# Skipping the embedding gather for out-of-range ids: prefilled row buffers, a bounds-checked indirect DMA, and a new fill semaphore between ScalarE and the Pool queue

A Trainium2 kernel in raw Bass, reviewed for correctness before it was run.

## The reference

~~~python
import numpy as np
import jax
import jax.numpy as jnp
def _softmax(x, axis=-1):
    return jax.nn.softmax(x, axis=axis)
def _gelu(x):
    return jax.nn.gelu(x, approximate=True)
def _silu(x):
    return jax.nn.silu(x)
def _sigmoid(x):
    return jax.nn.sigmoid(x)
def _layernorm(x, axis=-1, eps=1e-05):
    m = jnp.mean(x, axis=axis, keepdims=True)
    v = jnp.var(x, axis=axis, keepdims=True)
    return (x - m) / jnp.sqrt(v + eps)
def _scatter_add(tgt, idx, src, axis=0):
    return tgt.at[idx].add(src)
def _segment_sum(src, seg, n):
    return jax.ops.segment_sum(src, seg, n)
kernel_name = 'mk_rec_standalone_d1_rec_r8_72999e'
def setup_inputs(seed: int=0):
    np.random.seed(seed)
    _w = jnp.asarray
    def _rec_inputs():
        import jax
        import jax.numpy as jnp
        _rk = jax.random.key(seed)
        r_ids = jnp.stack([jax.random.randint(jax.random.fold_in(jax.random.fold_in(_rk, 1), 0), (2048,), 449, 999945, jnp.int32), jax.random.randint(jax.random.fold_in(jax.random.fold_in(_rk, 1), 1), (2048,), 18, 999839, jnp.int32), jax.random.randint(jax.random.fold_in(jax.random.fold_in(_rk, 1), 2), (2048,), 611, 999903, jnp.int32), jax.random.randint(jax.random.fold_in(jax.random.fold_in(_rk, 1), 3), (2048,), 200, 999716, jnp.int32), jax.random.randint(jax.random.fold_in(jax.random.fold_in(_rk, 1), 4), (2048,), 1, 999701, jnp.int32), jax.random.randint(jax.random.fold_in(jax.random.fold_in(_rk, 1), 5), (2048,), 64, 999919, jnp.int32), jax.random.randint(jax.random.fold_in(jax.random.fold_in(_rk, 1), 6), (2048,), 28, 999409, jnp.int32), jax.random.randint(jax.random.fold_in(jax.random.fold_in(_rk, 1), 7), (2048,), 49, 999881, jnp.int32), jax.random.randint(jax.random.fold_in(jax.random.fold_in(_rk, 1), 8), (2048,), 81, 999921, jnp.int32), jax.random.randint(jax.random.fold_in(jax.random.fold_in(_rk, 1), 9), (2048,), 341, 999959, jnp.int32), jax.random.randint(jax.random.fold_in(jax.random.fold_in(_rk, 1), 10), (2048,), 145, 999885, jnp.int32), jax.random.randint(jax.random.fold_in(jax.random.fold_in(_rk, 1), 11), (2048,), 1564, 999830, jnp.int32), jax.random.randint(jax.random.fold_in(jax.random.fold_in(_rk, 1), 12), (2048,), 427, 999549, jnp.int32), jax.random.randint(jax.random.fold_in(jax.random.fold_in(_rk, 1), 13), (2048,), 331, 999050, jnp.int32), jax.random.randint(jax.random.fold_in(jax.random.fold_in(_rk, 1), 14), (2048,), 3, 999906, jnp.int32), jax.random.randint(jax.random.fold_in(jax.random.fold_in(_rk, 1), 15), (2048,), 62, 999689, jnp.int32), jax.random.randint(jax.random.fold_in(jax.random.fold_in(_rk, 1), 16), (2048,), 30, 999653, jnp.int32), jax.random.randint(jax.random.fold_in(jax.random.fold_in(_rk, 1), 17), (2048,), 574, 999883, jnp.int32), jax.random.randint(jax.random.fold_in(jax.random.fold_in(_rk, 1), 18), (2048,), 275, 999449, jnp.int32), jax.random.randint(jax.random.fold_in(jax.random.fold_in(_rk, 1), 19), (2048,), 6, 999437, jnp.int32), jax.random.randint(jax.random.fold_in(jax.random.fold_in(_rk, 1), 20), (2048,), 171, 999767, jnp.int32), jax.random.randint(jax.random.fold_in(jax.random.fold_in(_rk, 1), 21), (2048,), 782, 999991, jnp.int32), jax.random.randint(jax.random.fold_in(jax.random.fold_in(_rk, 1), 22), (2048,), 11, 999726, jnp.int32), jax.random.randint(jax.random.fold_in(jax.random.fold_in(_rk, 1), 23), (2048,), 276, 999500, jnp.int32), jax.random.randint(jax.random.fold_in(jax.random.fold_in(_rk, 1), 24), (2048,), 29, 999909, jnp.int32), jax.random.randint(jax.random.fold_in(jax.random.fold_in(_rk, 1), 25), (2048,), 42, 124982, jnp.int32)], axis=1)
        return r_ids
    r_ids = _rec_inputs()
    def _L0_rec_setup():
        import jax, jax.numpy as jnp
        import numpy as np
        B, F, E, H = (512, 26, 64, 125000)
        D = F * E
        key = jax.random.key(seed)
        ks = jax.random.split(key, 12)
        s = 0.02
        return {'ids': jax.random.randint(ks[0], (B, F), 0, H), 'emb': jax.random.normal(ks[1], (H, E), jnp.float32) * s, 'cross_w': jax.random.normal(ks[2], (3, D), jnp.float32) * s, 'cross_b': jnp.zeros((3, D), jnp.float32), 'w1': jax.random.normal(ks[3], (D, 1024), jnp.float32) * s, 'b1': jnp.zeros((1024,), jnp.float32), 'w2': jax.random.normal(ks[4], (1024, 512), jnp.float32) * s, 'b2': jnp.zeros((512,), jnp.float32), 'w3': jax.random.normal(ks[5], (512, 256), jnp.float32) * s, 'b3': jnp.zeros((256,), jnp.float32), 'out_w': jax.random.normal(ks[6], (D + 256, 1), jnp.float32) * s, 'out_b': jnp.zeros((), jnp.float32)}
    _L0_rec_all = _L0_rec_setup()
    _L0_rec_in = {k: v for k, v in _L0_rec_all.items() if k in ('emb', 'cross_w', 'cross_b', 'w1', 'b1', 'w2', 'b2', 'w3', 'b3', 'out_w', 'out_b')}
    del _L0_rec_all
    return {'r_ids': r_ids, 'L0_rec_emb': _L0_rec_in['emb'], 'L0_rec_cross_w': _L0_rec_in['cross_w'], 'L0_rec_cross_b': _L0_rec_in['cross_b'], 'L0_rec_w1': _L0_rec_in['w1'], 'L0_rec_b1': _L0_rec_in['b1'], 'L0_rec_w2': _L0_rec_in['w2'], 'L0_rec_b2': _L0_rec_in['b2'], 'L0_rec_w3': _L0_rec_in['w3'], 'L0_rec_b3': _L0_rec_in['b3'], 'L0_rec_out_w': _L0_rec_in['out_w'], 'L0_rec_out_b': _L0_rec_in['out_b']}
def reference(r_ids, L0_rec_emb, L0_rec_cross_w, L0_rec_cross_b, L0_rec_w1, L0_rec_b1, L0_rec_w2, L0_rec_b2, L0_rec_w3, L0_rec_b3, L0_rec_out_w, L0_rec_out_b):
    import jax
    import jax.numpy as jnp
    def _L0_rec_ref(ids, emb, cross_w, cross_b, w1, b1, w2, b2, w3, b3, out_w, out_b):
        import jax, jax.numpy as jnp
        import numpy as np
        B, F, E, H = (512, 26, 64, 125000)
        D = F * E
        x0 = emb[ids].reshape(ids.shape[0], -1)
        x = x0
        for i in range(cross_w.shape[0]):
            s = x @ cross_w[i]
            x = x0 * s[:, None] + cross_b[i] + x
        h = jax.nn.relu(x0 @ w1 + b1)
        h = jax.nn.relu(h @ w2 + b2)
        h = jax.nn.relu(h @ w3 + b3)
        logit = jnp.concatenate([x, h], axis=1) @ out_w + out_b
        return jax.nn.sigmoid(logit)
    y = _L0_rec_ref(r_ids, L0_rec_emb, L0_rec_cross_w, L0_rec_cross_b, L0_rec_w1, L0_rec_b1, L0_rec_w2, L0_rec_b2, L0_rec_w3, L0_rec_b3, L0_rec_out_w, L0_rec_out_b)
    return y
_drawn_inputs = setup_inputs
def setup_inputs(seed=0):
    import zlib
    import numpy as np
    out = dict(_drawn_inputs(seed))
    spreads = {'L0_rec_cross_b': (0.0, 0.8),
     'L0_rec_b1': (0.0, 0.8),
     'L0_rec_b2': (0.0, 0.8),
     'L0_rec_b3': (0.0, 0.494)}
    factors = {'L0_rec_emb': 8.0,
     'L0_rec_cross_w': 8.0,
     'L0_rec_w1': 8.0,
     'L0_rec_w2': 8.0,
     'L0_rec_w3': 8.0}
    for name, (base, spread) in spreads.items():
        noise = np.random.default_rng([zlib.crc32(name.encode()), seed]).standard_normal(out[name].shape)
        drawn = base * np.exp(spread * noise) if base else spread * noise
        out[name] = jnp.asarray(drawn.astype(out[name].dtype))
    for name, factor in factors.items():
        out[name] = (out[name] * factor).astype(out[name].dtype)
    return out
~~~

## The kernel before

This version passed the check below.

~~~python
import concourse.bass as bass
from concourse import mybir
from contextlib import ExitStack
def dcn_ranker_kernel(nc, r_ids, emb, cross_w, cross_b, w1, b1, w2, b2, w3, b3, out_w, out_b, out):
    F32 = mybir.dt.float32
    F32R = mybir.dt.float32r
    I32 = mybir.dt.int32
    ALU = mybir.AluOpType
    ACT = mybir.ActivationFunctionType
    P = 128
    B, F = r_ids.shape
    H, E = emb.shape
    D = F * E
    N1, N2, N3 = w1.shape[1], w2.shape[1], w3.shape[1]
    CROSS = cross_w.shape[0]
    TILES = B // P
    K1, K2, K3 = D // P, N1 // P, N2 // P
    VECS = CROSS + 1
    W1C = N1 + VECS
    FPK = P // E
    SIZES = [4, 4, 3, 2]
    NG = len(SIZES)
    GROUPS = [list(range(sum(SIZES[:g]), sum(SIZES[:g + 1]))) for g in range(NG)]
    assert sum(SIZES) == K1
    NF = [len(g) * FPK for g in GROUPS]
    F0 = [g[0] * FPK for g in GROUPS]
    cut = -(-W1C // 3)
    cut += cut % 2
    PIECES = [(0, cut), (cut, W1C - (W1C - cut) // 2), (W1C - (W1C - cut) // 2, W1C)]
    assert all((b - a) % 2 == 0 and 256 <= b - a <= 512 for a, b in PIECES)
    HB = N1 // P // 2
    assert N1 % P == 0 and N2 == 4 * P and N3 <= 512 and NG % 2 == 0 and HB * P <= 512
    STAGE = N1
    W2K, W3K = STAGE // N2, STAGE // N3
    LOADS = [("w1", k, 1) for k in range(K1)]
    LOADS += [("w2", k, W2K) for k in range(0, K2, W2K)]
    LOADS += [("w3", k, W3K) for k in range(0, K3, W3K)]
    SLOTS = 4
    W2_SPLIT = K1 + K2 // W2K
    SLOT = [n % SLOTS for n in range(K1)] + [2 + i % 2 for i in range(len(LOADS) - K1)]
    BEFORE = [max((m for m in range(n) if SLOT[m] == SLOT[n]), default=None) for n in range(len(LOADS))]
    USE = [sum(SLOT[m] == SLOT[n] for m in range(n + 1)) for n in range(len(LOADS))]
    SPLITS = [range(0, 7), range(7, 12), range(12, 16), range(16, len(LOADS))]
    assert all(GROUPS[g][-1] < SPLITS[g].stop for g in range(NG))
    ctx = ExitStack()
    with ctx:
        def sb(name, shape, dt=F32):
            return ctx.enter_context(nc.sbuf_tensor(name, shape, dt))
        def pb(name):
            return ctx.enter_context(nc.psum_tensor(name, [P, 512], F32))
        def sem(name):
            return ctx.enter_context(nc.semaphore(name))
        w1_hi, w1_lo = sb("w1_hi", [P, K1, W1C], F32R), sb("w1_lo", [P, K1, W1C], F32R)
        w2_hi, w2_lo = sb("w2_hi", [P, K2, N2], F32R), sb("w2_lo", [P, K2, N2], F32R)
        w3_hi, w3_lo = sb("w3_hi", [P, K3, N3], F32R), sb("w3_lo", [P, K3, N3], F32R)
        stage = sb("stage", [P, SLOTS, STAGE])
        h1, h2, h3 = stage[:, 2, :], stage[:, 3, 0:N2], stage[:, 3, N2:N2 + N3]
        b1_rows, b2_rows, b3_rows = sb("b1_rows", [P, N1]), sb("b2_rows", [P, N2]), sb("b3_rows", [P, N3])
        out_w_rows = sb("out_w_rows", [P, N3])
        out_b_rows = sb("out_b_rows", [P, 1])
        x_raw = sb("x_raw", [P, D])
        assert 2 * STAGE >= D
        x_buf = [x_raw[:, :], stage[:, 0:2, :].rearrange("p s c -> p (s c)")]
        xT_hi, xT_lo = sb("xT_hi", [P, K1, P], F32R), sb("xT_lo", [P, K1, P], F32R)
        h1T_hi, h1T_lo = sb("h1T_hi", [P, K2, P], F32R), sb("h1T_lo", [P, K2, P], F32R)
        h2T_hi, h2T_lo = sb("h2T_hi", [P, K3, P], F32R), sb("h2T_lo", [P, K3, P], F32R)
        ids = sb("ids", [P, TILES * F], I32)
        idx = sb("idx", [P, TILES * F], I32)
        assert D - 2 * TILES * F >= NF[0] * E
        clamped, wrap = x_raw[:, D - TILES * F:D], x_raw[:, D - 2 * TILES * F:D - TILES * F]
        VR = (2 * CROSS + 1) * K1
        vec_rows = sb("vec_rows", [VR, P])
        vec_cols = sb("vec_cols", [P, VR])
        identity = sb("identity", [P, P])
        ones = sb("ones", [P, P])
        bias_sums = sb("bias_sums", [P, CROSS, K1])
        products = sb("products", [P, K1])
        sums, partials = sb("sums", [P, CROSS]), sb("partials", [P, CROSS])
        consts = sb("consts", [P, CROSS])
        dots = sb("dots", [P, TILES, VECS])
        h3_dots = sb("h3_dots", [P, TILES])
        scale = sb("scale", [P, TILES])
        term = sb("term", [P, TILES])
        logits = sb("logits", [P, TILES])
        result = sb("result", [P, TILES])
        table = sb("table", [P, 1])
        l1_bank = [pb(f"l1_bank{i}") for i in range(3)]
        l2_bank = pb("l2_bank")
        x_bank = [pb(f"x_bank{i}") for i in range(2)]
        h_bank = [pb(f"h_bank{i}") for i in range(2)]
        l3_bank = h_bank[1]
        ids_loaded = sem("ids_loaded")
        vecs_loaded = sem("vecs_loaded")
        rows_loaded = sem("rows_loaded")
        stage_loaded = [sem(f"stage_loaded{i}") for i in range(SLOTS)]
        hi_split = sem("hi_split")
        weights_split = sem("weights_split")
        identity_set = sem("identity_set")
        ones_set = sem("ones_set")
        vecs_transposed = sem("vecs_transposed")
        vec_cols_ready = sem("vec_cols_ready")
        cross_hi_ready = sem("cross_hi_ready")
        cross_ready = sem("cross_ready")
        partials_ready = sem("partials_ready")
        consts_summed = sem("consts_summed")
        consts_ready = sem("consts_ready")
        gathered = [[sem(f"gathered{b}_{g}") for g in range(NG)] for b in range(2)]
        idx_ready = sem("idx_ready")
        x_transposed = sem("x_transposed")
        xT_hi_ready = sem("xT_hi_ready")
        xT_ready = sem("xT_ready")
        l1_done = sem("l1_done")
        h1_ready = sem("h1_ready")
        h1_transposed = sem("h1_transposed")
        h1T_hi_ready = sem("h1T_hi_ready")
        h1T_ready = sem("h1T_ready")
        l2_done = sem("l2_done")
        h2_ready = sem("h2_ready")
        h2_transposed = sem("h2_transposed")
        h2T_hi_ready = sem("h2T_hi_ready")
        h2T_ready = sem("h2T_ready")
        l3_done = sem("l3_done")
        h3_ready = sem("h3_ready")
        h3_read = sem("h3_read")
        chained = sem("chained")
        logits_ready = sem("logits_ready")
        result_ready = sem("result_ready")
        stored = sem("stored")
        block = ctx.enter_context(nc.Block())
        @block.sync
        def _(sync):
            sync.dma_start(ids[:, :], r_ids.rearrange("(p t) f -> p (t f)", p=P)).then_inc(ids_loaded, 16)
            for n, (name, k, m) in enumerate(LOADS):
                if BEFORE[n] is not None:
                    sync.wait_ge(weights_split, BEFORE[n] + 1)
                src = {"w1": w1, "w2": w2, "w3": w3}[name][k * P:(k + m) * P, :]
                dst = stage[:, SLOT[n], :]
                if m > 1:
                    src = src.rearrange("(m p) c -> p m c", m=m)
                    dst = dst.rearrange("p (m c) -> p m c", m=m)
                sync.dma_start(dst, src).then_inc(stage_loaded[SLOT[n]], 16)
                if n == K1 - 1:
                    for rows, vec in ((b1_rows, b1), (b2_rows, b2), (b3_rows, b3), (out_w_rows, out_w[D:D + N3, 0]), (out_b_rows, out_b)):
                        sync.dma_start(rows[:, :], vec.rearrange("(o n) -> o n", o=1).broadcast_to([P, rows.shape[1]])).then_inc(rows_loaded, 16)
            sync.wait_ge(result_ready, 1)
            sync.dma_start(out[:, 0].rearrange("(p t) -> p t", p=P), result[:, :]).then_inc(stored, 16)
            sync.wait_ge(stored, 16)
        @block.gpsimd
        def _(pool):
            pool.memset(identity[:, :], 0.0).then_inc(identity_set, 1)
            pool.wait_ge(identity_set, 1)
            pool.affine_select(out=identity[:, :], in_=identity[:, :], compare_op=ALU.not_equal, fill=1.0,
                               base=0, pattern=[[-1, P]], channel_multiplier=1).then_inc(identity_set, 1)
            pool.memset(ones[:, :], 1.0).then_inc(ones_set, 1)
            for t in range(TILES):
                for g in range(NG):
                    if t == 0:
                        pool.wait_ge(idx_ready, 1 if g == 0 else 2)
                    elif t == 1:
                        pool.wait_ge(weights_split, K1)
                    else:
                        pool.wait_ge(x_transposed, NG * (t - 2) + g + 1)
                    for f in range(F0[g], F0[g] + NF[g]):
                        pool.indirect_dma_start(
                            out=x_buf[t % 2][:, f * E:(f + 1) * E], out_offset=None, in_=emb,
                            in_offset=bass.IndirectOffsetOnAxis(ap=idx[:, t * F + f:t * F + f + 1], axis=0),
                        ).then_inc(gathered[t % 2][g], 16)
        @block.scalar
        def _(act):
            act.dma_start(vec_rows[0:CROSS * K1, :], cross_w.rearrange("v (k p) -> (v k) p", p=P)).then_inc(vecs_loaded, 16)
            act.dma_start(vec_rows[CROSS * K1:VECS * K1, :],
                          out_w[0:D, 0].rearrange("(k p) -> k p", p=P)).then_inc(vecs_loaded, 16)
            act.dma_start(vec_rows[VECS * K1:VR, :], cross_b.rearrange("v (k p) -> (v k) p", p=P)).then_inc(vecs_loaded, 16)
            act.wait_ge(ones_set, 1)
            act.activation(table[:, :], ones[:, 0:1], ACT.Sigmoid)
            def split_hi(n):
                name, k, m = LOADS[n]
                act.wait_ge(stage_loaded[SLOT[n]], 16 * USE[n])
                dst = {"w1": w1_hi, "w2": w2_hi, "w3": w3_hi}[name][:, k:k + m, 0:STAGE // m]
                src = stage[:, SLOT[n], :].rearrange("p (m c) -> p m c", m=m)
                act.activation(dst, src, ACT.Copy).then_inc(hi_split, 1)
            def x_hi(t, g):
                act.wait_ge(x_transposed, NG * t + g + 1)
                ks, n = GROUPS[g], len(GROUPS[g])
                act.activation(xT_hi[:, ks[0]:ks[0] + n, :].rearrange("p k b -> p (k b)"),
                               x_bank[g % 2][:, 0:n * P], ACT.Copy).then_inc(xT_hi_ready, 1)
            def h1_hi(t):
                for half in range(2):
                    act.wait_ge(h1_transposed, 2 * t + half + 1)
                    act.activation(h1T_hi[:, half * HB:(half + 1) * HB, :].rearrange("p k b -> p (k b)"),
                                   h_bank[half][:, 0:HB * P], ACT.Relu).then_inc(h1T_hi_ready, 1)
            def h2_hi(t):
                act.wait_ge(h2_transposed, t + 1)
                act.activation(h2T_hi[:, :, :].rearrange("p k b -> p (k b)"), h_bank[0][:, 0:K3 * P],
                               ACT.Relu).then_inc(h2T_hi_ready, 1)
            def first_step():
                for g in range(NG):
                    for n in SPLITS[g]:
                        split_hi(n)
                    x_hi(0, g)
                h1_hi(0)
                x_hi(1, 0)
            def step(t, h2_of=None):
                x_hi(t, 1)
                if h2_of is not None:
                    h2_hi(h2_of)
                x_hi(t, 2)
                x_hi(t, 3)
                x_hi(t + 1, 0)
                h1_hi(t)
            def last_step(t):
                x_hi(t, 1)
                h2_hi(t - 2)
                x_hi(t, 2)
                x_hi(t, 3)
                h2_hi(t - 1)
                h1_hi(t)
                h2_hi(t)
            act.wait_ge(vecs_transposed, 1)
            act.activation(vec_cols[:, :], h_bank[0][:, 0:VR], ACT.Copy).then_inc(vec_cols_ready, 1)
            act.wait_ge(vec_cols_ready, 1)
            act.activation(w1_hi[:, :, N1:W1C], vec_cols[:, 0:VECS * K1].rearrange("p (v k) -> p k v", v=VECS),
                           ACT.Copy).then_inc(cross_hi_ready, 1)
            first_step()
            step(1)
            for t in range(2, TILES - 1):
                step(t, h2_of=t - 2)
            last_step(TILES - 1)
            act.wait_ge(logits_ready, 1)
            act.activation(result[:, :], logits[:, :], ACT.Sigmoid).then_inc(result_ready, 1)
        @block.vector
        def _(dve):
            links = [0]
            def link(instruction):
                links[0] += 1
                instruction.then_inc(chained, 1)
                dve.wait_ge(chained, links[0])
            def split_lo(n):
                name, k, m = LOADS[n]
                dve.wait_ge(hi_split, n + 1)
                hi, lo = {"w1": (w1_hi, w1_lo), "w2": (w2_hi, w2_lo), "w3": (w3_hi, w3_lo)}[name]
                src = stage[:, SLOT[n], :].rearrange("p (m c) -> p m c", m=m)
                dve.tensor_tensor(lo[:, k:k + m, 0:STAGE // m], src, hi[:, k:k + m, 0:STAGE // m].bitcast(F32),
                                  ALU.subtract).then_inc(weights_split, 1)
            def x_lo(t, g):
                dve.wait_ge(xT_hi_ready, NG * t + g + 1)
                ks, n = GROUPS[g], len(GROUPS[g])
                dve.tensor_tensor(xT_lo[:, ks[0]:ks[0] + n, :].rearrange("p k b -> p (k b)"), x_bank[g % 2][:, 0:n * P],
                                  xT_hi[:, ks[0]:ks[0] + n, :].rearrange("p k b -> p (k b)").bitcast(F32),
                                  ALU.subtract).then_inc(xT_ready, 1)
            def relu_lo(bank, cols, hi, lo, done):
                dve.scalar_tensor_tensor(out=lo, in0=bank[:, 0:cols], scalar=0.0, in1=hi.bitcast(F32),
                                         op0=ALU.max, op1=ALU.subtract).then_inc(done, 1)
            def l1_out(t):
                dve.wait_ge(l1_done, t + 1)
                for (a, b), bank in zip(PIECES, l1_bank):
                    e = min(b, N1)
                    dve.tensor_tensor(h1[:, a:e], bank[:, 0:e - a], b1_rows[:, a:e], ALU.add)
                a = PIECES[-1][0]
                dve.tensor_copy(dots[:, t, :],
                                l1_bank[-1][:, N1 - a:W1C - a]).then_inc(h1_ready, 1)
            def l2_out(t):
                dve.wait_ge(l2_done, t + 1)
                dve.tensor_tensor(h2[:, :], l2_bank[:, 0:N2], b2_rows[:, :], ALU.add).then_inc(h2_ready, 1)
            def l3_out(t):
                dve.wait_ge(l3_done, t + 1)
                dve.tensor_tensor(h3[:, :], l3_bank[:, 0:N3], b3_rows[:, :], ALU.add).then_inc(h3_ready, 1)
                dve.wait_ge(h3_ready, t + 1)
                dve.scalar_tensor_tensor(out=h3[:, :], in0=h3[:, :], scalar=0.0, in1=out_w_rows[:, :], op0=ALU.max,
                                         op1=ALU.mult, accum_out=h3_dots[:, t:t + 1]).then_inc(h3_read, 1)
            def h1_lo(t):
                for half in range(2):
                    dve.wait_ge(h1T_hi_ready, 2 * t + half + 1)
                    part = slice(half * HB, (half + 1) * HB)
                    relu_lo(h_bank[half], HB * P, h1T_hi[:, part, :].rearrange("p k b -> p (k b)"),
                            h1T_lo[:, part, :].rearrange("p k b -> p (k b)"), h1T_ready)
            def h2_lo(t):
                dve.wait_ge(h2T_hi_ready, t + 1)
                relu_lo(h_bank[0], K3 * P, h2T_hi[:, :, :].rearrange("p k b -> p (k b)"),
                        h2T_lo[:, :, :].rearrange("p k b -> p (k b)"), h2T_ready)
            def cross_consts():
                b = vec_cols[:, VECS * K1:VR].rearrange("p (v k) -> p v k", v=CROSS)
                link(dve.tensor_copy(bias_sums[:, 0, :], b[:, 0, :]))
                for i in range(1, CROSS):
                    link(dve.tensor_tensor(bias_sums[:, i, :], bias_sums[:, i - 1, :], b[:, i, :], ALU.add))
                for i in range(CROSS):
                    link(dve.tensor_tensor_reduce(out=products[:, :], in0=bias_sums[:, i, :],
                                                  in1=vec_cols[:, (i + 1) * K1:(i + 2) * K1], scale=1.0, scalar=0.0,
                                                  op0=ALU.mult, op1=ALU.add, accum_out=sums[:, i:i + 1]))
                dve.tensor_copy(partials[:, :], sums[:, :]).then_inc(partials_ready, 1)
            def cross_logits():
                dve.wait_ge(consts_ready, 1)
                dve.wait_ge(h1_ready, TILES)
                link(dve.tensor_scalar(scale[:, :], dots[:, :, 0], 1.0, None, ALU.add))
                for i in range(1, CROSS):
                    link(dve.tensor_tensor(term[:, :], scale[:, :], dots[:, :, i], ALU.mult))
                    link(dve.scalar_tensor_tensor(out=scale[:, :], in0=term[:, :], scalar=consts[:, i - 1:i],
                                                  in1=scale[:, :], op0=ALU.add, op1=ALU.add))
                link(dve.tensor_tensor(scale[:, :], scale[:, :], dots[:, :, CROSS], ALU.mult))
                link(dve.tensor_scalar(term[:, :], scale[:, :], consts[:, CROSS - 1:CROSS], out_b_rows[:, 0:1], ALU.add, ALU.add))
            def first_step():
                for g in range(NG):
                    for n in SPLITS[g]:
                        split_lo(n)
                    if g == 0:
                        cross_consts()
                    x_lo(0, g)
                dve.wait_ge(consts_summed, 1)
                dve.tensor_copy(consts[:, :], h_bank[1][:, 0:CROSS]).then_inc(consts_ready, 1)
                dve.wait_ge(rows_loaded, 5 * 16)
                dve.wait_ge(weights_split, len(LOADS))
                l1_out(0)
                h1_lo(0)
                x_lo(1, 0)
                l2_out(0)
            def step(t, behind=True):
                x_lo(t, 1)
                if behind:
                    h2_lo(t - 2)
                x_lo(t, 2)
                if behind:
                    l3_out(t - 2)
                x_lo(t, 3)
                l1_out(t)
                x_lo(t + 1, 0)
                if behind:
                    l2_out(t - 1)
                h1_lo(t)
            def last_step(t):
                x_lo(t, 1)
                h2_lo(t - 2)
                x_lo(t, 2)
                l3_out(t - 2)
                l2_out(t - 1)
                x_lo(t, 3)
                h2_lo(t - 1)
                l1_out(t)
                l3_out(t - 1)
                h1_lo(t)
                cross_logits()
                l2_out(t)
                h2_lo(t)
                l3_out(t)
            def to_indices(a, b):
                c, w = clamped[:, a:b], wrap[:, a:b]
                link(dve.tensor_scalar(c, ids[:, a:b], float(-H), float(H - 1), ALU.max, ALU.min))
                link(dve.tensor_scalar(w, c, 0.0, float(H), ALU.is_lt, ALU.mult))
                link(dve.tensor_tensor(idx[:, a:b], c, w, ALU.add))
                dve.sem_inc(idx_ready, 1)
            dve.wait_ge(ids_loaded, 16)
            to_indices(0, F)
            to_indices(F, TILES * F)
            dve.wait_ge(cross_hi_ready, 1)
            dve.tensor_tensor(w1_lo[:, :, N1:W1C], vec_cols[:, 0:VECS * K1].rearrange("p (v k) -> p k v", v=VECS),
                              w1_hi[:, :, N1:W1C].bitcast(F32), ALU.subtract).then_inc(cross_ready, 1)
            T = TILES - 1
            first_step()
            step(1, behind=False)
            for t in range(2, T):
                step(t)
            last_step(T)
            dve.wait_ge(h3_read, TILES)
            dve.tensor_tensor(logits[:, :], term[:, :], h3_dots[:, :], ALU.add).then_inc(logits_ready, 1)
        @block.tensor
        def _(pe):
            def three_passes(bank_of, hi, lo, w_hi, w_lo, k, last_k):
                for n, (x, w) in enumerate(((hi, w_hi), (hi, w_lo), (lo, w_hi))):
                    for bank, a, b in bank_of:
                        done = pe.matmul(bank[:, 0:b - a], x[:, k, :], w[:, k, a:b],
                                         start=(k == 0 and n == 0), stop=(k == last_k and n == 2))
                return done
            def transpose_x(t, g):
                if NG * t + g >= 2:
                    pe.wait_ge(xT_ready, NG * t + g - 1)
                pe.wait_ge(gathered[t % 2][g], 16 * NF[g] * (t // 2 + 1))
                for i, k in enumerate(GROUPS[g]):
                    done = pe.transpose(x_bank[g % 2][:, i * P:(i + 1) * P], x_buf[t % 2][:, k * P:(k + 1) * P], identity[:, :])
                done.then_inc(x_transposed, 1)
            def l1(t, g, part=slice(None), first=False):
                ks = GROUPS[g][part]
                if ks[0] == 0 and t > 0:
                    pe.wait_ge(h1_ready, t)
                pe.wait_ge(xT_ready, NG * t + g + 1)
                for k in ks:
                    if first:
                        pe.wait_ge(weights_split, k + 1)
                    done = three_passes([(l1_bank[i], a, b) for i, (a, b) in enumerate(PIECES)],
                                        xT_hi, xT_lo, w1_hi, w1_lo, k, K1 - 1)
                if ks[-1] == K1 - 1:
                    done.then_inc(l1_done, 1)
            def transpose_h1(t, l3s_read=None):
                pe.wait_ge(h1_ready, t + 1)
                for half in range(2):
                    if half == 1 and l3s_read is not None:
                        pe.wait_ge(h3_ready, l3s_read)
                    for i in range(HB):
                        k = half * HB + i
                        done = pe.transpose(h_bank[half][:, i * P:(i + 1) * P], h1[:, k * P:(k + 1) * P], identity[:, :])
                    done.then_inc(h1_transposed, 1)
            def l2(t, ks):
                pe.wait_ge(h1T_ready, 2 * t + 1 + ks[-1] // HB)
                for k in ks:
                    done = three_passes([(l2_bank, 0, N2)], h1T_hi, h1T_lo, w2_hi, w2_lo, k, K2 - 1)
                if ks[-1] == K2 - 1:
                    done.then_inc(l2_done, 1)
            def transpose_h2(t, bank_read=None):
                pe.wait_ge(h2_ready, t + 1)
                if bank_read is not None:
                    pe.wait_ge(h1T_ready, bank_read)
                for i in range(K3):
                    done = pe.transpose(h_bank[0][:, i * P:(i + 1) * P], h2[:, i * P:(i + 1) * P], identity[:, :])
                done.then_inc(h2_transposed, 1)
            def l3(t):
                pe.wait_ge(h2T_ready, t + 1)
                for k in range(K3):
                    done = three_passes([(l3_bank, 0, N3)], h2T_hi, h2T_lo, w3_hi, w3_lo, k, K3 - 1)
                done.then_inc(l3_done, 1)
            BODY, LAST = slice(0, -1), slice(-1, None)
            def first_step():
                transpose_x(0, 0)
                for g in range(NG):
                    l1(0, g, BODY, first=True)
                    if g < NG - 1:
                        transpose_x(0, g + 1)
                    l1(0, g, LAST, first=True)
                pe.wait_ge(ones_set, 1)
                pe.wait_ge(partials_ready, 1)
                pe.matmul(h_bank[1][:, 0:CROSS], ones[:, :], partials[:, :], start=True, stop=True).then_inc(consts_summed, 1)
                pe.wait_ge(consts_ready, 1)
                transpose_h1(0)
                pe.wait_ge(weights_split, W2_SPLIT)
                l2(0, range(0, HB))
                transpose_x(1, 0)
                l2(0, range(HB, K2))
                l1(1, 0, BODY)
            L2_PARTS = [range(i * K2 // NG, (i + 1) * K2 // NG) for i in range(NG)]
            def second_step():
                t = 1
                for g in range(1, NG):
                    transpose_x(t, g)
                    l1(t, g - 1, LAST)
                    l1(t, g, BODY)
                transpose_x(t + 1, 0)
                l1(t, NG - 1, LAST)
                transpose_h1(t)
                l1(t + 1, 0)
            def step(t):
                transpose_x(t, 1)
                transpose_h2(t - 2, bank_read=2 * t - 1)
                l2(t - 1, L2_PARTS[0])
                l1(t, 1)
                transpose_x(t, 2)
                l3(t - 2)
                l2(t - 1, L2_PARTS[1])
                l1(t, 2)
                transpose_x(t, 3)
                l2(t - 1, L2_PARTS[2])
                l1(t, 3)
                transpose_x(t + 1, 0)
                l2(t - 1, L2_PARTS[3])
                transpose_h1(t, l3s_read=t - 1)
                l1(t + 1, 0)
            def last_step(t):
                transpose_x(t, 1)
                transpose_h2(t - 2, bank_read=2 * t - 1)
                l2(t - 1, L2_PARTS[0])
                l1(t, 1)
                transpose_x(t, 2)
                l3(t - 2)
                l2(t - 1, L2_PARTS[1])
                l2(t - 1, L2_PARTS[2])
                l2(t - 1, L2_PARTS[3])
                l1(t, 2)
                transpose_x(t, 3)
                transpose_h2(t - 1)
                l1(t, 3)
                pe.wait_ge(h3_ready, t - 1)
                l3(t - 1)
                transpose_h1(t, l3s_read=t)
                l2(t, range(0, HB))
                l2(t, range(HB, K2))
                transpose_h2(t)
                pe.wait_ge(h3_ready, t)
                l3(t)
            pe.wait_ge(identity_set, 2)
            pe.wait_ge(vecs_loaded, 3 * 16)
            pe.transpose(h_bank[0][:, 0:VR], vec_rows[:, :], identity[0:VR, 0:VR]).then_inc(vecs_transposed, 1)
            pe.wait_ge(cross_ready, 1)
            first_step()
            second_step()
            for t in range(2, TILES - 1):
                step(t)
            last_step(TILES - 1)
_INS = ["r_ids", "L0_rec_emb", "L0_rec_cross_w", "L0_rec_cross_b", "L0_rec_w1", "L0_rec_b1", "L0_rec_w2", "L0_rec_b2",
        "L0_rec_w3", "L0_rec_b3", "L0_rec_out_w", "L0_rec_out_b"]
def kernel(**inputs):
    import numpy as _np
    import concourse.bacc as _bacc
    from concourse import mybir as _mybir
    from concourse.bass_utils import run_bass_kernel_spmd as _run
    nc = _bacc.Bacc("TRN2", target_bir_lowering=False, num_devices=1)
    arrays, args = {}, []
    for name in _INS:
        a = _np.ascontiguousarray(inputs[name])
        if a.ndim == 0:
            a = a.reshape(1)
        arrays[f"in_{name}"] = a
        args.append(nc.dram_tensor(f"in_{name}", a.shape, _mybir.dt.from_np(a.dtype), kind="ExternalInput").ap())
    rows = inputs["r_ids"].shape[0]
    args.append(nc.dram_tensor("out_0", (rows, 1), _mybir.dt.float32, kind="ExternalOutput").ap())
    dcn_ranker_kernel(nc, *args)
    r = _run(nc, [arrays], core_ids=[0])
    return r.results[0]["out_0"]
~~~

## The change

Most ids lie far above the 125000-row table, and the reference clamps them all to the last row, so the kernel gathers the same row again and again. This version loads that row once into `end_row` and has ScalarE copy it into each group of `x_buf` before the group is gathered. Ids past the end are clamped to `H`, and `bounds_check=H - 1, oob_is_err=False` lets the indirect DMA skip them, leaving the prefilled row in place. The semaphore `buf_filled` tells Pool when a group's buffer is free and filled, replacing its earlier waits on `weights_split` and `x_transposed`.

~~~diff
--- before.py
+++ after.py
@@ -63,8 +63,9 @@
         x_buf = [x_raw[:, :], stage[:, 0:2, :].rearrange("p s c -> p (s c)")]
         xT_hi, xT_lo = sb("xT_hi", [P, K1, P], F32R), sb("xT_lo", [P, K1, P], F32R)
         h1T_hi, h1T_lo = sb("h1T_hi", [P, K2, P], F32R), sb("h1T_lo", [P, K2, P], F32R)
         h2T_hi, h2T_lo = sb("h2T_hi", [P, K3, P], F32R), sb("h2T_lo", [P, K3, P], F32R)
+        end_row = sb("end_row", [P, E])
         ids = sb("ids", [P, TILES * F], I32)
         idx = sb("idx", [P, TILES * F], I32)
         assert D - 2 * TILES * F >= NF[0] * E
         clamped, wrap = x_raw[:, D - TILES * F:D], x_raw[:, D - 2 * TILES * F:D - TILES * F]
@@ -89,8 +90,10 @@
         x_bank = [pb(f"x_bank{i}") for i in range(2)]
         h_bank = [pb(f"h_bank{i}") for i in range(2)]
         l3_bank = h_bank[1]
         ids_loaded = sem("ids_loaded")
+        end_row_loaded = sem("end_row_loaded")
+        buf_filled = sem("buf_filled")
         vecs_loaded = sem("vecs_loaded")
         rows_loaded = sem("rows_loaded")
         stage_loaded = [sem(f"stage_loaded{i}") for i in range(SLOTS)]
         hi_split = sem("hi_split")
@@ -155,36 +158,41 @@
             for t in range(TILES):
                 for g in range(NG):
                     if t == 0:
                         pool.wait_ge(idx_ready, 1 if g == 0 else 2)
-                    elif t == 1:
-                        pool.wait_ge(weights_split, K1)
-                    else:
-                        pool.wait_ge(x_transposed, NG * (t - 2) + g + 1)
+                    pool.wait_ge(buf_filled, NG * t + g + 1)
                     for f in range(F0[g], F0[g] + NF[g]):
                         pool.indirect_dma_start(
                             out=x_buf[t % 2][:, f * E:(f + 1) * E], out_offset=None, in_=emb,
                             in_offset=bass.IndirectOffsetOnAxis(ap=idx[:, t * F + f:t * F + f + 1], axis=0),
+                            bounds_check=H - 1, oob_is_err=False,
                         ).then_inc(gathered[t % 2][g], 16)
         @block.scalar
         def _(act):
             act.dma_start(vec_rows[0:CROSS * K1, :], cross_w.rearrange("v (k p) -> (v k) p", p=P)).then_inc(vecs_loaded, 16)
             act.dma_start(vec_rows[CROSS * K1:VECS * K1, :],
                           out_w[0:D, 0].rearrange("(k p) -> k p", p=P)).then_inc(vecs_loaded, 16)
             act.dma_start(vec_rows[VECS * K1:VR, :], cross_b.rearrange("v (k p) -> (v k) p", p=P)).then_inc(vecs_loaded, 16)
+            act.dma_start(end_row[:, :], emb[H - 1:H, :].broadcast_to([P, E])).then_inc(end_row_loaded, 16)
             act.wait_ge(ones_set, 1)
             act.activation(table[:, :], ones[:, 0:1], ACT.Sigmoid)
             def split_hi(n):
                 name, k, m = LOADS[n]
                 act.wait_ge(stage_loaded[SLOT[n]], 16 * USE[n])
                 dst = {"w1": w1_hi, "w2": w2_hi, "w3": w3_hi}[name][:, k:k + m, 0:STAGE // m]
                 src = stage[:, SLOT[n], :].rearrange("p (m c) -> p m c", m=m)
                 act.activation(dst, src, ACT.Copy).then_inc(hi_split, 1)
+            def fill(t, g):
+                act.activation(x_buf[t % 2][:, F0[g] * E:(F0[g] + NF[g]) * E].rearrange("p (f e) -> p f e", e=E),
+                               end_row[:, :].rearrange("p (o e) -> p o e", o=1).broadcast_to([P, NF[g], E]),
+                               ACT.Copy).then_inc(buf_filled, 1)
             def x_hi(t, g):
                 act.wait_ge(x_transposed, NG * t + g + 1)
                 ks, n = GROUPS[g], len(GROUPS[g])
                 act.activation(xT_hi[:, ks[0]:ks[0] + n, :].rearrange("p k b -> p (k b)"),
                                x_bank[g % 2][:, 0:n * P], ACT.Copy).then_inc(xT_hi_ready, 1)
+                if t + 2 < TILES:
+                    fill(t + 2, g)
             def h1_hi(t):
                 for half in range(2):
                     act.wait_ge(h1_transposed, 2 * t + half + 1)
                     act.activation(h1T_hi[:, half * HB:(half + 1) * HB, :].rearrange("p k b -> p (k b)"),
@@ -196,8 +204,12 @@
             def first_step():
                 for g in range(NG):
                     for n in SPLITS[g]:
                         split_hi(n)
+                        if n == K1:
+                            act.wait_ge(weights_split, K1)
+                            for i in range(NG):
+                                fill(1, i)
                     x_hi(0, g)
                 h1_hi(0)
                 x_hi(1, 0)
             def step(t, h2_of=None):
@@ -215,8 +227,12 @@
                 x_hi(t, 3)
                 h2_hi(t - 1)
                 h1_hi(t)
                 h2_hi(t)
+            act.wait_ge(end_row_loaded, 16)
+            act.wait_ge(idx_ready, 2)
+            for g in range(NG):
+                fill(0, g)
             act.wait_ge(vecs_transposed, 1)
             act.activation(vec_cols[:, :], h_bank[0][:, 0:VR], ACT.Copy).then_inc(vec_cols_ready, 1)
             act.wait_ge(vec_cols_ready, 1)
             act.activation(w1_hi[:, :, N1:W1C], vec_cols[:, 0:VECS * K1].rearrange("p (v k) -> p k v", v=VECS),
@@ -342,9 +358,9 @@
                 h2_lo(t)
                 l3_out(t)
             def to_indices(a, b):
                 c, w = clamped[:, a:b], wrap[:, a:b]
-                link(dve.tensor_scalar(c, ids[:, a:b], float(-H), float(H - 1), ALU.max, ALU.min))
+                link(dve.tensor_scalar(c, ids[:, a:b], float(-H), float(H), ALU.max, ALU.min))
                 link(dve.tensor_scalar(w, c, 0.0, float(H), ALU.is_lt, ALU.mult))
                 link(dve.tensor_tensor(idx[:, a:b], c, w, ALU.add))
                 dve.sem_inc(idx_ready, 1)
             dve.wait_ge(ids_loaded, 16)
~~~

## The check

The check is the build for the chip, then a run in the instruction-level simulator with its race detector on. The run must end, and the outputs must be finite and agree with the reference within bounds. The ways it can end:

A. it passes
B. a data race: two accesses to the same memory (SBUF, PSUM or DRAM) that nothing orders, a PSUM bank conflict among them
C. a semaphore race: a wait that different increments can meet, or an increment or clear that is not ordered with a wait and can change what the wait sees
D. deadlock or hang: instructions wait on each other for ever, whether the build finds the cycle, the simulator stops, or the run times out
E. NaN or inf turns up in an output or on the way
F. wrong values: finite, but they differ from the reference by more than the check allows
G. a read of memory that was never written or still holds another tile's data, or an access out of bounds
H. the build refuses the kernel: no space, an operand or instruction that the hardware rules do not allow, or a check of the builder such as low-precision accumulation
I. the chip stops the program with an error

## The review, before the run

Sizes: TILES = 16, F = 26, K1 = 13, NG = 4, NF = 8, 8, 6, 4, and 18 loads. SPLITS is 0..6, 7..11, 12..15, 16..17.

**`buf_filled`: order of increments against waits (least trusted).** Pool waits `buf_filled >= NG * t + g + 1`. That assumes the fills come in (t, g) order. Only ScalarE increments the semaphore, so its program order decides what each count means.

- Counts 1 to 4 are `fill(0, 0..3)`, before `first_step`.
- In `first_step`, g = 0 runs splits 0..6 and then `x_hi(0, 0)`. That now ends with `fill(t + 2, g)`, so count 5 is `fill(2, 0)`.
- g = 1 runs splits 7..11 and then `x_hi(0, 1)`, so count 6 is `fill(2, 1)`.
- g = 2 reaches `if n == K1` at n = 13. It waits for `weights_split` 13 and runs `fill(1, 0..3)`, which are counts 7 to 10.
- Counts 11 and 12 are `fill(2, 2)` and `fill(2, 3)`. From 13 on the order is regular.

Pool's four waits for t = 1 are 5, 6, 7 and 8. They are met by `fill(2,0)`, `fill(2,1)`, `fill(1,0)` and `fill(1,1)`. No gather of tile 1 is therefore ordered after its own fill.

**Consequences in `x_buf[1]`, which is stage slots 0 and 1.**

- Gather (1, 0) writes columns 0..511 of slot 0 once the count is 5. At that point ScalarE has only finished splits 0..6.
- Sync's load n = 8 into slot 0 waits for `weights_split` 5, and load n = 12 waits for 9. Neither is ordered with the gather. Nor are the ScalarE and VectorE reads of those slots in `split_hi` and `split_lo`.
- Gather (1, 1) at count 6 has the same exposure in columns 512..1023 of slot 0.
- All four gathers write the bytes that `fill(1, g)` writes, with nothing between them. If the fill lands second, it replaces valid gathered rows with the end row.

The removed line `pool.wait_ge(weights_split, K1)` used to order this. ScalarE still waits on it before `fill(1, i)`, but Pool's count does not reach that fill. Timing might hide the damage, because Pool first issues 26 gathers for tile 0. The accesses are still unordered, and a detector that follows semaphores sees them.

**Tile 2 and later.** Gather (2, 0) waits for 9, and its fill was count 5. Gathers (2, 2) and (2, 3) wait for 11 and 12, which are their own fills. Later tiles match exactly. The total is 64 increments against a last wait of 64, so the final wait is reachable.

**Reuse of a group's buffer.** `fill(t + 2, g)` follows `x_hi`'s wait on `x_transposed`. TensorE has therefore finished reading, and the earlier gather had landed before that. Safe.

**`clamped` and `wrap` in `x_raw`.** `act.wait_ge(idx_ready, 2)` holds the tile 0 fills until VectorE's linked operations complete. Safe.

**`end_row`.** It has one DMA on its own semaphore, waited at 16. Safe.

**Deadlock.** ScalarE at n = 13 waits for `weights_split` 13. VectorE needs `hi_split` 13, from split 12, and `x_hi(0, 0)` and `x_hi(0, 1)`; all are already issued. No cycle.

**Indices and values.** Ids of `H` or more become `H`, which exceeds `bounds_check` and is skipped onto a copy of row H − 1. Negative ids still wrap, and the values are exact in fp32. A skipped row should not withhold the DMA's completion increment.

**Space and build.** My count of SBUF is about 210.8 kB before, plus 256 bytes, against about 208 KiB usable per the Trainium skill's SBUF page. It fits with little room. The fill operands are three-dimensional, with a zero-step read and distinct writes, so legal.

**Semaphore race.** `buf_filled` has one incrementing engine in a fixed order, so each wait is met by one determinate increment. It is simply the wrong one for tile 1.

**PSUM and matmul groups.** Unchanged.

Chances: A 4%, B 86%, C 2%, D 1%, E 1%, F 3%, G 1%, H 1%, I 1%.

Forecast: B.

## The result

The version failed with a data race.

~~~text
RaceCondition: Single-core race (core 0)
WRITE(stage) without proper synchronization with prior op READ(stage) which is Activation instruction #22, but this WRITE is only synchronized with Activation instructions through #20. The current op is SDMA packets on SWDGE queue 0 (qPoolDynamic) engines 0,1,2,3,4,5,6,7,8,9,10,11,12,13,14,15 (#26 on engine 0).
Prior Instruction I-1455 : ACT Activation wait:S[stage_loaded0]>=48 out=[dt.float32r@w1_hi_set+8224:[[13364, 128], [1, 1024]]] in=[dt.float32@stage_set:[[4096, 128], [1, 1024]], 0, 1, 0] func=ActivationFunctionType.Copy  update:S[hi_split]++1
Current Instruction I-190 :  PL DMACopy out=[dt.float32@stage_set:[[4096, 128], [1, 64]]] in=[dt.float32@in_L0_rec_emb_set:[[64, 125000], [1, 64]], dt.int32@idx_set+26:[[416, 128], [1, 1]], R[Pool_val_124999_188]] queue=qPoolDynamic mode=Copy oob_is_err=False cce_op=AluOpType.bypass single_packet=False ant_dge_precooked=False  update:S[gathered1_0]+=16
~~~

## The repair

A later version passed the same check. Against the failing version:

~~~diff
--- before.py
+++ after.py
@@ -92,7 +92,7 @@
         l3_bank = h_bank[1]
         ids_loaded = sem("ids_loaded")
         end_row_loaded = sem("end_row_loaded")
-        buf_filled = sem("buf_filled")
+        buf_filled = [sem(f"buf_filled{b}") for b in range(2)]
         vecs_loaded = sem("vecs_loaded")
         rows_loaded = sem("rows_loaded")
         stage_loaded = [sem(f"stage_loaded{i}") for i in range(SLOTS)]
@@ -159,7 +159,7 @@
                 for g in range(NG):
                     if t == 0:
                         pool.wait_ge(idx_ready, 1 if g == 0 else 2)
-                    pool.wait_ge(buf_filled, NG * t + g + 1)
+                    pool.wait_ge(buf_filled[t % 2], NG * (t // 2) + g + 1)
                     for f in range(F0[g], F0[g] + NF[g]):
                         pool.indirect_dma_start(
                             out=x_buf[t % 2][:, f * E:(f + 1) * E], out_offset=None, in_=emb,
@@ -184,7 +184,7 @@
             def fill(t, g):
                 act.activation(x_buf[t % 2][:, F0[g] * E:(F0[g] + NF[g]) * E].rearrange("p (f e) -> p f e", e=E),
                                end_row[:, :].rearrange("p (o e) -> p o e", o=1).broadcast_to([P, NF[g], E]),
-                               ACT.Copy).then_inc(buf_filled, 1)
+                               ACT.Copy).then_inc(buf_filled[t % 2], 1)
             def x_hi(t, g):
                 act.wait_ge(x_transposed, NG * t + g + 1)
                 ks, n = GROUPS[g], len(GROUPS[g])
~~~

## Why

The fault is an order assumption about one counter. Pool waits with `pool.wait_ge(buf_filled, NG * t + g + 1)`, which is right only if ScalarE issues its fills in the order of t, then g. ScalarE does not do so.

**Order of increments.** With NG = 4 and K1 = 13:

- Counts 1 to 4 are `fill(0, 0..3)`.
- In `first_step`, splits 0 to 6 are followed by `x_hi(0, 0)`. It now ends with `fill(t + 2, g)`, so count 5 is `fill(2, 0)`.
- Splits 7 to 11 and `x_hi(0, 1)` give count 6, `fill(2, 1)`.
- Only after split 13 does `if n == K1` run `act.wait_ge(weights_split, K1)` and `fill(1, i)`, which are counts 7 to 10.

Pool's first gather of tile 1 waits for 4·1 + 0 + 1 = 5. `fill(2, 0)` meets that, and it fills the other buffer. The change had removed Pool's own `pool.wait_ge(weights_split, K1)`, so nothing else held this gather back.

**The message.** The fields below fit this account.

- The current instruction reads `idx_set+26`. With F = 26 that is t = 1, f = 0. It writes 64 columns at the start of `stage`, that is `x_buf[1]`, stage slot 0.
- The prior instruction writes `w1_hi_set+8224`. With W1C = 1028 that is k = 8, so it is `split_hi(8)`. Slot 0 takes loads 0, 4, 8 and 12; load 8 is the third, so its wait is 16·3 = 48, as printed.
- Count ScalarE's DMA starts and activations from 1, leaving out waits. Four DMAs, the Sigmoid, four fills, two vector copies, splits 0 to 6 and `x_hi(0, 0)` make 19. `fill(2, 0)` is #20, split 7 is #21 and split 8 is #22. The tool says the write is ordered "through #20" and conflicts with "#22". The numbering rule is inferred, but both numbers agree with it.

**The repair.** It has three edits, and all belong to the cure. `buf_filled` becomes one semaphore per buffer, the fill increments `buf_filled[t % 2]`, and Pool waits on `buf_filled[t % 2]` for `NG * (t // 2) + g + 1`.

Within one buffer the fills are in order: tiles 0, 2, 4 and so on for buffer 0, and tiles 1, 3, 5 and so on for buffer 1. Tile 1 now waits for 1 to 4 of the second semaphore, which only `fill(1, 0..3)` can supply. Those fills come after `weights_split` has reached 13, so every `w1` load and split in slots 0 and 1 is finished. Each semaphore gets 32 increments, and its last wait is for 32.

This is a cure, not a silencing. Every gather now waits for the fill of its own group, and the old `weights_split` order reaches Pool through that fill. The repaired version passed the same check.

**Not settled.** The detector stopped at the first conflict. By the code, gather (1, 0) is also unordered against `split_lo` of chunk 8, against loads 8 and 12 and against `fill(1, 0)`. None of these appears in the message. It does not tell whether the values would have come out wrong; it only lists the read as the prior operation in that run.

## On a chip

Harm is possible on a chip and depends on timing: an early gather could overwrite a `w1` chunk before it is split, or a later load or `fill(1, g)` could overwrite gathered rows, giving wrong logits with no error. This rests on the code and on the Trainium skill's big-picture page, which says that the engines are independent and that unsynchronised access to the same memory is a real hazard. No chip run is shown, and in the simulated run the conflicting read was listed as the earlier operation.

## The review in hindsight

The review named the cause and the letter. The deciding step was writing out which fill supplies each count, and setting "counts 7 to 10" for `fill(1, 0..3)` beside "Pool's four waits for t = 1 are 5, 6, 7 and 8". Its first consequence, that at count 5 "ScalarE has only finished splits 0..6", is the tool's message: ordered through `fill(2, 0)`, in conflict with `split_hi(8)`.

It also separated the two race letters correctly. One engine increments in a fixed order, so each wait is met by a definite increment, which for tile 1 is the wrong one, and the report was a data race.

One statement is too broad: "Gather (1, 1) at count 6 has the same exposure". By the review's own list, count 6 follows splits 7 to 11, so ScalarE's read of chunk 8 is ordered before that gather. What stays open there is chunk 8's `split_lo`, load 12 with its splits, and `fill(1, 1)`.

## What to carry to other kernels

When one semaphore counts events for several buffers, list the producer's increments in its program order and set each beside the wait that relies on it; matching totals, 64 against 64 here, prove nothing about which event met a wait. Take care where a change adds the increment to a helper that already runs in pipeline order, since work for a later tile may then come before work for an earlier one. When a change replaces a direct wait with an indirect one, check that the new count really passes through the instruction that does the old waiting. One semaphore per buffer made counts and events agree here.
